# A change to a kernel

A Trainium2 kernel in raw Bass. Each change is traced through the code before it is run; then its result is given, and at the end why.

## The inputs

From the reference program:

~~~python
kernel_name = 'mk_dlrm_tower_d1_rec_r8_d5a166'
~~~

The reference program's inputs, by name, type and shape:

~~~text
dense_ctx: float32 [512, 16]
ids: int32 [512, 40]
tbl_0: float32 [125000, 64]
tbl_1: float32 [1000, 64]
tbl_2: float32 [1000, 64]
tbl_3: float32 [1250, 64]
tbl_4: float32 [1000, 64]
tbl_5: float32 [125000, 64]
tbl_6: float32 [12500, 64]
tbl_7: float32 [12500, 64]
tbl_8: float32 [12500, 64]
tbl_9: float32 [125000, 64]
tbl_10: float32 [12500, 64]
tbl_11: float32 [1000, 64]
tbl_12: float32 [1000, 64]
tbl_13: float32 [12500, 64]
tbl_14: float32 [1250, 64]
tbl_15: float32 [1250, 64]
tbl_16: float32 [1000, 64]
tbl_17: float32 [1000, 64]
tbl_18: float32 [1000, 64]
tbl_19: float32 [1250, 64]
tbl_20: float32 [12500, 64]
tbl_21: float32 [1000, 64]
tbl_22: float32 [1250, 64]
tbl_23: float32 [1250, 64]
tbl_24: float32 [1250, 64]
tbl_25: float32 [1250, 64]
tbl_26: float32 [1250, 64]
tbl_27: float32 [12500, 64]
tbl_28: float32 [1000, 64]
tbl_29: float32 [1250, 64]
tbl_30: float32 [1000, 64]
tbl_31: float32 [1000, 64]
tbl_32: float32 [1000, 64]
tbl_33: float32 [1250, 64]
tbl_34: float32 [1250, 64]
tbl_35: float32 [1250, 64]
tbl_36: float32 [1250, 64]
tbl_37: float32 [1250, 64]
tbl_38: float32 [1250, 64]
tbl_39: float32 [1000, 64]
W_top1: float32 [796, 512]
b_top1: float32 [512]
W_top2: float32 [512, 256]
b_top2: float32 [256]
W_top3: float32 [256, 1]
L0_rec_W: float32 [780, 64, 64]
~~~

## The kernel

This version passes the check below.

~~~python
from contextlib import ExitStack
import numpy as np
import concourse.bass as bass
from concourse import mybir
F32 = mybir.dt.float32
F32R = mybir.dt.float32r
I32 = mybir.dt.int32
ALU = mybir.AluOpType
ACT = mybir.ActivationFunctionType
P = 128
B, F, D = 512, 40, 64
BT = B // P
NPAIR = F // 2
ND = 16
N1, N2 = 512, 256
SEL_ROWS = 32
BANK_TILES = 64
CHUNK_STEPS = 8
SLOTS = 2 * CHUNK_STEPS
RAW, HL, STAT = 3, 2, 3
UB, PB = 3, 4
def plan():
    blocks = []
    for k in reversed(range(NPAIR)):
        steps = []
        for m in reversed(range(k + 1, NPAIR)):
            if k % 2 == 0 and m == k + 1:
                steps.append([(2 * k, (2 * m, 2 * m + 1), ("pair", m)), (2 * k + 1, (2 * k, 2 * m), ("even", k // 2))])
            else:
                steps.append([(2 * k + c, (2 * m, 2 * m + 1), ("pair", m)) for c in range(2)])
        if k % 2:
            steps.append([(2 * k + 1, (2 * k - 1, 2 * k), ("odd", k // 2))])
        blocks.append((k, steps))
    return blocks
BLOCKS = plan()
STEPS = [(k, n, st) for k, steps in BLOCKS for n, st in enumerate(steps)]
TILES = [(s, c) for s, (_, _, st) in enumerate(STEPS) for c in range(len(st))]
NS, NT = len(STEPS), len(TILES)
NCHUNK = NS // CHUNK_STEPS
NBANK = -(-NT // BANK_TILES)
LAST = NT - (NBANK - 1) * BANK_TILES
assert NS % CHUNK_STEPS == 0 and NT * 2 == F * (F - 1) // 2 and LAST % 3 == 0
def z_place(n):
    bank, i = divmod(n, BANK_TILES)
    q, across = (i % 4, 4) if bank < NBANK - 1 else (i % 3, 3)
    return bank, q, i // across
def z_groups():
    groups, n = [], 0
    while n < NT:
        w = 4 if n // BANK_TILES < NBANK - 1 else 3
        groups.append(list(range(n, n + w)))
        n += w
    return groups
GROUPS = z_groups()
def build(nc, dense_t, ids, tables, w_pairs, w1_main, w1_last, w1_dense, b1, w2, b2, w3, out):
    with ExitStack() as ctx:
        def sb(name, shape, dt=F32):
            return ctx.enter_context(nc.sbuf_tensor(name, shape, dt))
        def ps(name, shape):
            return ctx.enter_context(nc.psum_tensor(name, shape, F32))
        def sem(name):
            return ctx.enter_context(nc.semaphore(name))
        idx = sb("idx", [P, BT, F], I32)
        rows = sb("rows", [P, F * BT * D])
        rows_v = rows[:, :].rearrange("p (k q c d) -> p k q c d", k=NPAIR, q=BT, c=2)
        V = sb("V", [P, NPAIR, B])
        VX = sb("VX", [P, 2, B])
        xs = sb("xs", [P, 2, 2, B], F32R)
        X = sb("X", [P, 2, 2, 2, B], F32R)
        wraw = sb("wraw", [P, RAW, SLOTS * D])
        wh = sb("wh", [P, HL, SLOTS * D], F32R)
        wl = sb("wl", [P, HL, SLOTS * D], F32R)
        wst = sb("wst", [P, STAT, SLOTS, 2 * D], F32R)
        prod = sb("prod", [P, PB, 2, B])
        zT = sb("zT", [P, NBANK, B])
        ident = sb("ident", [P, P])
        sel = sb("sel", [P, 2 * SEL_ROWS - 2])
        b1_sb = sb("b1_sb", [P, N1 // P])
        b2_sb = sb("b2_sb", [P, N2 // P])
        w3_sb = sb("w3_sb", [P, N2 // P])
        y_sb = sb("y_sb", [1, B])
        mlp_fields = (NBANK * N1 + N1 // P * N2) // (BT * D)
        mlp = rows[:, (F - mlp_fields) * BT * D:]
        w1_sb = mlp[:, 0:NBANK * N1].rearrange("p (k n) -> p k n", k=NBANK)
        w2_sb = mlp[:, NBANK * N1:].rearrange("p (k n) -> p k n", k=N1 // P)
        mlp_pair = (F - mlp_fields) // 2
        h1 = prod[:, 0:2].rearrange("p a c b -> p (a c) b")
        h2 = prod[:, 2]
        U = [ps(f"U{i}", [P, 2, B]) for i in range(UB)]
        zp = ps("zp", [P, B])
        T = ps("T", [P, B])
        ids_in = sem("ids_in")
        small_in = sem("small_in")
        w_mlp_in = sem("w_mlp_in")
        ident0, ident_ready = sem("ident0"), sem("ident_ready")
        sel0, sel_ready = sem("sel0"), sem("sel_ready")
        w1_zeroed = sem("w1_zeroed")
        rows_in = [sem(f"rows_in{k}") for k in range(NPAIR)]
        transposed = sem("transposed")
        v_saved, t_saved = sem("v_saved"), sem("t_saved")
        vx_in = sem("vx_in")
        x_low = sem("x_low")
        x_in = [sem(f"x_in{i}") for i in range(2)]
        raw_in = [sem(f"raw_in{i}") for i in range(RAW)]
        w_high, w_low = sem("w_high"), sem("w_low")
        w_placed = sem("w_placed")
        u_done = sem("u_done")
        mult_done = sem("mult_done")
        z_done = sem("z_done")
        z_saved = sem("z_saved")
        h_done, h_saved = sem("h_done"), sem("h_saved")
        y_done, y_saved, y_out = sem("y_done"), sem("y_saved"), sem("y_out")
        order = [("T", NPAIR - 1)]
        s = 0
        for k, steps in BLOCKS:
            if k:
                order.append(("T", k - 1))
            for _ in steps:
                order.append(("U", s))
                s += 1
        last_step_of = {}
        for s, (k, _, _) in enumerate(STEPS):
            last_step_of[k] = s
        first_step_of = {k: last_step_of[k] - len(steps) + 1 for k, steps in BLOCKS}
        step_of_tile = [s for s, _ in TILES]
        first_tile = {}
        for n, (s, c) in enumerate(TILES):
            first_tile.setdefault(s, n)
        group_of_tile = {n: g for g, tiles in enumerate(GROUPS) for n in tiles}
        last_group_of_bank = {n // BANK_TILES: g for g, tiles in enumerate(GROUPS) for n in tiles}
        Z_LAG = 2
        def arrival(k):
            return NPAIR - 1 - k
        block = ctx.enter_context(nc.Block())
        @block.gpsimd
        def _(pool):
            pool.memset(ident[:, :], 0.0).then_inc(ident0, 1)
            pool.wait_ge(ident0, 1)
            pool.affine_select(out=ident[:, :], in_=ident[:, :], compare_op=ALU.not_equal, fill=1.0, base=0,
                               pattern=[[-1, P]], channel_multiplier=1).then_inc(ident_ready, 1)
            pool.wait_ge(ids_in, 16)
            for k in reversed(range(NPAIR)):
                for f in (2 * k, 2 * k + 1):
                    for q in range(BT):
                        pool.indirect_dma_start(rows_v[:, k, q, f % 2, :], None, tables[f],
                                                bass.IndirectOffsetOnAxis(ap=idx[:, q, f:f + 1], axis=0)
                                                ).then_inc(rows_in[k], 16)
            pool.wait_ge(transposed, arrival(mlp_pair) + 1)
            pool.memset(w1_sb[0:96, NBANK - 1, :], 0.0).then_inc(w1_zeroed, 1)
        @block.sync
        def _(sp):
            sp.dma_start(idx[:, :, :], ids.rearrange("(q p) f -> p q f", p=P)).then_inc(ids_in, 16)
            def load_raw(j):
                if j >= RAW:
                    sp.wait_ge(w_low, j - RAW + 1)
                    sp.wait_ge(w_placed, 4 * (j - RAW + 1))
                sp.dma_start(wraw[:, j % RAW, :], w_pairs[j]).then_inc(raw_in[j % RAW], 16)
            def spread_pair(k):
                a = arrival(k)
                sp.wait_ge(t_saved, a + 1)
                sp.wait_ge(x_low, a + 1)
                if a >= 2:
                    sp.wait_ge(u_done, last_step_of[k + 2] + 1)
                for c in range(2):
                    for half in range(2):
                        sp.dma_start(X[half * D:(half + 1) * D, a % 2, c].bitcast(F32),
                                     xs[c * D:(c + 1) * D, a % 2].bitcast(F32)).then_inc(x_in[a % 2], 16)
            def place_pairs(l):
                sp.wait_ge(v_saved, arrival(2 * l) + 1)
                if 2 * l + 2 < NPAIR:
                    sp.wait_ge(mult_done, last_step_of[2 * l + 2] + 1)
                for i in range(2):
                    sp.dma_start(VX[0:D, i, :], V[i * D:(i + 1) * D, 2 * l, :]).then_inc(vx_in, 16)
                    sp.dma_start(VX[D:P, i, :], V[0:D, 2 * l + 1, :]).then_inc(vx_in, 16)
            for j in range(RAW):
                load_raw(j)
            sp.dma_start(b1_sb[:, :], b1).then_inc(small_in, 16)
            sp.dma_start(b2_sb[:, :], b2).then_inc(small_in, 16)
            sp.dma_start(w3_sb[:, :], w3).then_inc(small_in, 16)
            sp.dma_start(zT[96:96 + ND, NBANK - 1, :], dense_t).then_inc(small_in, 16)
            load_raw(RAW)
            for what, x in order:
                if what == "T":
                    spread_pair(x)
                    if x % 2 == 0:
                        place_pairs(x // 2)
                if what == "U" and x % CHUNK_STEPS == 0 and x // CHUNK_STEPS + RAW + 1 < NCHUNK:
                    load_raw(x // CHUNK_STEPS + RAW + 1)
            sp.wait_ge(w1_zeroed, 1)
            sp.dma_start(w1_sb[:, 0:NBANK - 1, :], w1_main).then_inc(w_mlp_in, 16)
            for q in range(3):
                n = 2 * LAST // 3
                sp.dma_start(w1_sb[32 * q:32 * q + n, NBANK - 1, :], w1_last[q]).then_inc(w_mlp_in, 16)
            sp.dma_start(w1_sb[96:96 + ND, NBANK - 1, :], w1_dense).then_inc(w_mlp_in, 16)
            sp.dma_start(w2_sb, w2).then_inc(w_mlp_in, 16)
            sp.wait_ge(y_saved, 1)
            sp.dma_start(out.rearrange("b o -> o b"), y_sb[0:1, :]).then_inc(y_out, 16)
            sp.wait_ge(y_out, 16)
        @block.scalar
        def _(act):
            def split_high(j):
                act.wait_ge(raw_in[j % RAW], 16 * (j // RAW + 1))
                if j >= HL:
                    act.wait_ge(w_low, j - HL + 1)
                nc.scalar.copy(wh[:, j % HL, :], wraw[:, j % RAW, :]).then_inc(w_high, 1)
            def place(j, half, q, part):
                nc.scalar.copy(wst[half * D:(half + 1) * D, j % STAT, :, q * D:(q + 1) * D],
                               part[q * D:(q + 1) * D, :].rearrange("p (t e) -> p t e", e=D)).then_inc(w_placed, 1)
            def place_weights(j):
                if j >= STAT:
                    act.wait_ge(u_done, CHUNK_STEPS * (j - STAT + 1))
                for q in range(2):
                    place(j, q, q, wraw[:, j % RAW, :])
                act.wait_ge(w_low, j + 1)
                for q in range(2):
                    place(j, 1 - q, q, wl[:, j % HL, :].bitcast(F32))
            def save_transposes(k):
                a = arrival(k)
                act.wait_ge(transposed, a + 1)
                nc.scalar.copy(V[:, k, :], T[:, :]).then_inc(v_saved, 1)
                if a >= 2:
                    act.wait_ge(x_in[a % 2], 64 * (a // 2))
                nc.scalar.copy(xs[:, a % 2, 0, :], T[:, :]).then_inc(t_saved, 1)
            def save_z(bank):
                act.wait_ge(z_done, last_group_of_bank[bank] + 1)
                n = P if bank < NBANK - 1 else 96
                nc.scalar.copy(zT[0:n, bank, :], zp[0:n, :]).then_inc(z_saved, 1)
            for j in range(2):
                split_high(j)
            for j in range(2):
                place_weights(j)
            g, saved = 0, 0
            for what, x in order:
                if what == "T":
                    save_transposes(x)
                else:
                    if x % CHUNK_STEPS == 0 and x // CHUNK_STEPS + 2 < NCHUNK:
                        split_high(x // CHUNK_STEPS + 2)
                    if x % CHUNK_STEPS == 2 and x // CHUNK_STEPS + 2 < NCHUNK:
                        place_weights(x // CHUNK_STEPS + 2)
                    while g < len(GROUPS) and step_of_tile[GROUPS[g][-1]] <= x - Z_LAG:
                        g += 1
                    while saved < NBANK - 1 and last_group_of_bank[saved] < g:
                        save_z(saved)
                        saved += 1
            while saved < NBANK:
                save_z(saved)
                saved += 1
            act.wait_ge(small_in, 64)
            for n in range(N1 // P):
                act.wait_ge(h_done, n + 1)
                nc.scalar.activation(h1[:, n, :], U[n // 2][:, n % 2, :], ACT.Relu,
                                     bias=b1_sb[:, n:n + 1]).then_inc(h_saved, 1)
            for n in range(N2 // P):
                act.wait_ge(h_done, N1 // P + n + 1)
                nc.scalar.activation(h2[:, n, :], U[2][:, n, :], ACT.Relu,
                                     bias=b2_sb[:, n:n + 1]).then_inc(h_saved, 1)
            act.wait_ge(y_done, 1)
            nc.scalar.copy(y_sb[0:1, :], T[0:1, :]).then_inc(y_saved, 1)
        @block.vector
        def _(dve):
            def split_low(j):
                dve.wait_ge(w_high, j + 1)
                if j >= HL:
                    dve.wait_ge(w_placed, 4 * (j - HL + 1))
                nc.vector.tensor_tensor(wl[:, j % HL, :], wraw[:, j % RAW, :], wh[:, j % HL, :].bitcast(F32),
                                        ALU.subtract).then_inc(w_low, 1)
            def split_pair(k):
                a = arrival(k)
                dve.wait_ge(t_saved, a + 1)
                nc.vector.tensor_tensor(xs[:, a % 2, 1, :], V[:, k, :], xs[:, a % 2, 0, :].bitcast(F32),
                                        ALU.subtract).then_inc(x_low, 1)
            def multiply(s):
                k, n, st = STEPS[s]
                names = [kind for _, _, kind in st]
                dve.wait_ge(u_done, s + 1)
                if s >= PB:
                    old = s - PB
                    dve.wait_ge(z_done, group_of_tile[first_tile[old] + len(STEPS[old][2]) - 1] + 1)
                pairs = [m for name, m in names if name == "pair"]
                if pairs:
                    dve.wait_ge(v_saved, arrival(min(pairs)) + 1)
                for name, l in names:
                    if name != "pair":
                        dve.wait_ge(vx_in, 64 * (NPAIR // 2 - l))
                p, u = prod[:, s % PB], U[s % UB]
                if len(st) == 1:
                    last = nc.vector.tensor_tensor(p[:, 0, :], u[:, 0, :], VX[:, 1, :], ALU.mult)
                elif names[1][0] == "even":
                    nc.vector.tensor_tensor(p[:, 0, :], u[:, 0, :], V[:, names[0][1], :], ALU.mult)
                    last = nc.vector.tensor_tensor(p[:, 1, :], u[:, 1, :], VX[:, 0, :], ALU.mult)
                else:
                    m = names[0][1]
                    last = nc.vector.tensor_tensor(p[:, :, :], u[:, :, :],
                                                   V[:, m:m + 1, :].broadcast_to([P, 2, B]), ALU.mult)
                last.then_inc(mult_done, 1)
            nc.vector.memset(sel[:, :], 0.0).then_inc(sel0, 1)
            dve.wait_ge(sel0, 1)
            for q in range(2):
                nc.vector.memset(sel[q * D:(q + 1) * D, SEL_ROWS - 2 + q:SEL_ROWS - 1 + q], 1.0).then_inc(sel_ready, 1)
            for j in range(2):
                split_low(j)
            waiting = []
            for what, x in order:
                if what == "T":
                    waiting.append((x, 1))
                else:
                    multiply(x)
                    if x % CHUNK_STEPS == 0 and x // CHUNK_STEPS + 2 < NCHUNK:
                        split_low(x // CHUNK_STEPS + 2)
                    waiting = [(k, n - 1) for k, n in waiting]
                due = [k for k, n in waiting if n < 0 or what == "T" and (x == NPAIR - 1 or len(BLOCKS[arrival(x) - 1][1]) < 3)
                       or what == "U" and x == last_step_of[STEPS[x][0]]]
                for k in due:
                    split_pair(k)
                waiting = [(k, n) for k, n in waiting if k not in due]
        @block.tensor
        def _(pe):
            def transposes(k):
                a = arrival(k)
                if a == 0:
                    pe.wait_ge(ident_ready, 1)
                else:
                    pe.wait_ge(t_saved, a)
                pe.wait_ge(rows_in[k], 2 * BT * 16)
                for q in range(BT):
                    last = nc.tensor.transpose(T[:, q * P:(q + 1) * P],
                                               rows_v[:, k, q, :, :].rearrange("p c d -> p (c d)"), ident[:, :])
                last.then_inc(transposed, 1)
            def products(s):
                k, n, st = STEPS[s]
                a = arrival(k)
                chunk = s // CHUNK_STEPS
                if s % CHUNK_STEPS == 0:
                    pe.wait_ge(w_placed, 4 * (chunk + 1))
                if n == 0:
                    pe.wait_ge(x_in[a % 2], 64 * (a // 2 + 1))
                if s >= UB:
                    pe.wait_ge(mult_done, s - UB + 1)
                for c, (centre, _, _) in enumerate(st):
                    slot = 2 * (s % CHUNK_STEPS) + c
                    for part in range(2):
                        last = nc.tensor.matmul(U[s % UB][:, c, :], wst[:, chunk % STAT, slot, :],
                                                X[:, a % 2, centre % 2, part, :], start=part == 0, stop=part == 1)
                last.then_inc(u_done, 1)
            def sums(g):
                tiles = GROUPS[g]
                bank = tiles[0] // BANK_TILES
                pe.wait_ge(mult_done, step_of_tile[tiles[-1]] + 1)
                if g == 0:
                    pe.wait_ge(sel_ready, 2)
                if tiles[0] % BANK_TILES == 0 and bank:
                    pe.wait_ge(z_saved, bank)
                for n in tiles:
                    _, q, r = z_place(n)
                    s, c = TILES[n]
                    of_quadrant = [m for m in range(bank * BANK_TILES, min(NT, (bank + 1) * BANK_TILES))
                                   if z_place(m)[1] == q]
                    last = nc.tensor.matmul(zp[SEL_ROWS * q:SEL_ROWS * (q + 1), :],
                                            sel[:, SEL_ROWS - 2 - 2 * r:2 * SEL_ROWS - 2 - 2 * r],
                                            prod[:, s % PB, c, :], start=n == of_quadrant[0],
                                            stop=n == of_quadrant[-1])
                last.then_inc(z_done, 1)
            g = 0
            for what, x in order:
                if what == "T":
                    transposes(x)
                else:
                    products(x)
                    while g < len(GROUPS) and step_of_tile[GROUPS[g][-1]] <= x - Z_LAG:
                        sums(g)
                        g += 1
            while g < len(GROUPS):
                sums(g)
                g += 1
            pe.wait_ge(w_mlp_in, 16 * 6)
            pe.wait_ge(small_in, 64)
            pe.wait_ge(z_saved, NBANK - 1)
            pe.wait_ge(mult_done, NS)
            for n in range(N1 // P):
                for b in range(NBANK - 1):
                    nc.tensor.matmul(U[n // 2][:, n % 2, :], w1_sb[:, b, n * P:(n + 1) * P], zT[:, b, :],
                                     start=b == 0, stop=False)
            pe.wait_ge(z_saved, NBANK)
            for n in range(N1 // P):
                nc.tensor.matmul(U[n // 2][:, n % 2, :], w1_sb[0:96 + ND, NBANK - 1, n * P:(n + 1) * P],
                                 zT[0:96 + ND, NBANK - 1, :], start=False, stop=True).then_inc(h_done, 1)
            for n in range(N2 // P):
                for b in range(N1 // P):
                    if n == 0:
                        pe.wait_ge(h_saved, b + 1)
                    last = nc.tensor.matmul(U[2][:, n, :], w2_sb[:, b, n * P:(n + 1) * P], h1[:, b, :],
                                            start=b == 0, stop=b == N1 // P - 1)
                last.then_inc(h_done, 1)
            pe.wait_ge(t_saved, NPAIR)
            for b in range(N2 // P):
                pe.wait_ge(h_saved, N1 // P + b + 1)
                last = nc.tensor.matmul(T[0:1, :], w3_sb[:, b:b + 1], h2[:, b, :], start=b == 0,
                                        stop=b == N2 // P - 1)
            last.then_inc(y_done, 1)
def laid_out(inputs):
    W = np.asarray(inputs["L0_rec_W"])
    number = {pair: n for n, pair in enumerate(zip(*np.triu_indices(F, k=1)))}
    zeros = np.zeros((D, D), W.dtype)
    w = [[[zeros, zeros] for _ in range(SLOTS)] for _ in range(NCHUNK)]
    order = []
    for n, (s, c) in enumerate(TILES):
        centre, partners, _ = STEPS[s][2][c]
        for q, j in enumerate(partners):
            p = number[(min(centre, j), max(centre, j))]
            w[s // CHUNK_STEPS][2 * (s % CHUNK_STEPS) + c][q] = W[p] if centre < j else W[p].T
            order.append(p)
    w_pairs = np.array(w).transpose(0, 2, 3, 1, 4).reshape(NCHUNK, P, SLOTS * D)
    W1 = np.asarray(inputs["W_top1"])
    main = np.zeros((NBANK - 1, P), np.int64)
    last = np.zeros((3, 2 * LAST // 3), np.int64)
    for n in range(NT):
        bank, q, r = z_place(n)
        for half in range(2):
            p = order[2 * n + half]
            if bank < NBANK - 1:
                main[bank, SEL_ROWS * q + 2 * r + half] = p
            else:
                last[q, 2 * r + half] = p
    W2 = np.asarray(inputs["W_top2"])
    return {
        "dense_t": np.asarray(inputs["dense_ctx"]).T,
        "ids": np.asarray(inputs["ids"]),
        **{f"tbl_{f}": np.asarray(inputs[f"tbl_{f}"]) for f in range(F)},
        "w_pairs": w_pairs,
        "w1_main": W1[main].transpose(1, 0, 2),
        "w1_last": W1[last],
        "w1_dense": W1[F * (F - 1) // 2:],
        "b1": np.asarray(inputs["b_top1"]).reshape(N1 // P, P).T,
        "w2": W2.reshape(N1 // P, P, N2).transpose(1, 0, 2),
        "b2": np.asarray(inputs["b_top2"]).reshape(N2 // P, P).T,
        "w3": np.asarray(inputs["W_top3"]).reshape(N2 // P, P).T,
    }
def kernel(**inputs):
    import concourse.bacc as bacc
    from concourse.bass_utils import run_bass_kernel_spmd
    nc = bacc.Bacc("TRN2", target_bir_lowering=False, num_devices=1)
    arrays, aps = {}, {}
    for name, a in laid_out(inputs).items():
        a = np.ascontiguousarray(a)
        arrays[f"in_{name}"] = a
        aps[name] = nc.dram_tensor(f"in_{name}", a.shape, mybir.dt.from_np(a.dtype), kind="ExternalInput").ap()
    out = nc.dram_tensor("out_y", (B, 1), F32, kind="ExternalOutput").ap()
    tables = [aps.pop(f"tbl_{f}") for f in range(F)]
    build(nc, tables=tables, out=out, **aps)
    r = run_bass_kernel_spmd(nc, [arrays], core_ids=[0])
    return r.results[0]["out_y"]
~~~

## The check

Each version is built for the chip and then run in the instruction-level simulator with its race detector on. The run must end, and the outputs must be finite and agree with the reference within bounds. A version can fail by a data race, a semaphore race, a deadlock, NaN or inf, wrong values, a read of memory that it has not written, or a refusal by the build. The simulator fills memory that was never written with NaN and refuses most reads of bytes that still belong to an earlier tile.

## Change 1, to the kernel above

~~~diff
--- before.py
+++ after.py
@@ -15,31 +15,58 @@
 N1, N2 = 512, 256
 SEL_ROWS = 32
 BANK_TILES = 64
+STEP_TILES = 2
 CHUNK_STEPS = 8
 SLOTS = 2 * CHUNK_STEPS
 RAW, HL, STAT = 3, 2, 3
 UB, PB = 3, 4
+ROW_GROUPS = 16
+ROW_BLOCKS = range(0, 8)
+PER_BANK = P // (4 * STEP_TILES * 2)
+class Step:
+    def __init__(self, k, tiles):
+        self.k, self.tiles = k, tiles
+        self.group = self.i = None
 def plan():
-    blocks = []
+    steps, groups, left = [], 0, ROW_GROUPS
     for k in reversed(range(NPAIR)):
-        steps = []
-        for m in reversed(range(k + 1, NPAIR)):
-            if k % 2 == 0 and m == k + 1:
-                steps.append([(2 * k, (2 * m, 2 * m + 1), ("pair", m)), (2 * k + 1, (2 * k, 2 * m), ("even", k // 2))])
+        share = -(-left // (k - ROW_BLOCKS.start + 1)) if k in ROW_BLOCKS else 0
+        ms = list(range(k + 1, NPAIR))
+        mine = []
+        if k % 2 == 0:
+            ms = ms[1:]
+        while ms:
+            if share and len(ms) >= 4 and (len(steps) + len(mine)) % CHUNK_STEPS <= CHUNK_STEPS - 4:
+                for i in range(4):
+                    m = ms.pop(0)
+                    mine.append(Step(k, [(2 * k + c, (2 * m, 2 * m + 1), ("pair", m)) for c in range(2)]))
+                    mine[-1].group, mine[-1].i = groups, i
+                groups, share, left = groups + 1, share - 1, left - 1
             else:
-                steps.append([(2 * k + c, (2 * m, 2 * m + 1), ("pair", m)) for c in range(2)])
+                m = ms.pop(0)
+                mine.append(Step(k, [(2 * k + c, (2 * m, 2 * m + 1), ("pair", m)) for c in range(2)]))
         if k % 2:
-            steps.append([(2 * k + 1, (2 * k - 1, 2 * k), ("odd", k // 2))])
-        blocks.append((k, steps))
-    return blocks
-BLOCKS = plan()
-STEPS = [(k, n, st) for k, steps in BLOCKS for n, st in enumerate(steps)]
-TILES = [(s, c) for s, (_, _, st) in enumerate(STEPS) for c in range(len(st))]
-NS, NT = len(STEPS), len(TILES)
+            mine.append(Step(k, [(2 * k + 1, (2 * k - 1, 2 * k), ("odd", k // 2))]))
+        else:
+            m = k + 1
+            mine.append(Step(k, [(2 * k, (2 * m, 2 * m + 1), ("pair", m)),
+                                 (2 * k + 1, (2 * k, 2 * m), ("even", k // 2))]))
+        steps += mine
+    assert groups == ROW_GROUPS
+    return steps
+STEPS = plan()
+NS = len(STEPS)
 NCHUNK = NS // CHUNK_STEPS
+TILES = [(s, c) for s, st in enumerate(STEPS) if st.group is None for c in range(len(st.tiles))]
+NT = len(TILES)
+NROWBANK = ROW_GROUPS // PER_BANK
 NBANK = -(-NT // BANK_TILES)
+NZ = NBANK + NROWBANK
 LAST = NT - (NBANK - 1) * BANK_TILES
-assert NS % CHUNK_STEPS == 0 and NT * 2 == F * (F - 1) // 2 and LAST % 3 == 0
+assert NS % CHUNK_STEPS == 0 and ROW_GROUPS % PER_BANK == 0 and LAST % 3 == 0
+assert NT * 2 + ROW_GROUPS * 16 == F * (F - 1) // 2
+def z_index(bank):
+    return bank if bank < NBANK - 1 else NZ - 1
 def z_place(n):
     bank, i = divmod(n, BANK_TILES)
     q, across = (i % 4, 4) if bank < NBANK - 1 else (i % 3, 3)
@@ -72,17 +99,20 @@
         wl = sb("wl", [P, HL, SLOTS * D], F32R)
         wst = sb("wst", [P, STAT, SLOTS, 2 * D], F32R)
         prod = sb("prod", [P, PB, 2, B])
-        zT = sb("zT", [P, NBANK, B])
+        zb = sb("zb", [P, BT, NROWBANK * P])
+        half = sb("half", [P, 2, 16, D // 2])
+        quarter = sb("quarter", [P, 2, 16, D // 4])
+        zT = sb("zT", [P, NZ, B])
         ident = sb("ident", [P, P])
         sel = sb("sel", [P, 2 * SEL_ROWS - 2])
         b1_sb = sb("b1_sb", [P, N1 // P])
         b2_sb = sb("b2_sb", [P, N2 // P])
         w3_sb = sb("w3_sb", [P, N2 // P])
         y_sb = sb("y_sb", [1, B])
-        mlp_fields = (NBANK * N1 + N1 // P * N2) // (BT * D)
+        mlp_fields = 2 * -(-(NZ * N1 + N1 // P * N2) // (2 * BT * D))
         mlp = rows[:, (F - mlp_fields) * BT * D:]
-        w1_sb = mlp[:, 0:NBANK * N1].rearrange("p (k n) -> p k n", k=NBANK)
-        w2_sb = mlp[:, NBANK * N1:].rearrange("p (k n) -> p k n", k=N1 // P)
+        w1_sb = mlp[:, 0:NZ * N1].rearrange("p (k n) -> p k n", k=NZ)
+        w2_sb = mlp[:, NZ * N1:NZ * N1 + N1 // P * N2].rearrange("p (k n) -> p k n", k=N1 // P)
         mlp_pair = (F - mlp_fields) // 2
         h1 = prod[:, 0:2].rearrange("p a c b -> p (a c) b")
         h2 = prod[:, 2]
@@ -108,26 +138,33 @@
         mult_done = sem("mult_done")
         z_done = sem("z_done")
         z_saved = sem("z_saved")
+        halved, quartered = sem("halved"), sem("quartered")
+        row_summed = sem("row_summed")
+        r_transposed, r_saved = sem("r_transposed"), sem("r_saved")
         h_done, h_saved = sem("h_done"), sem("h_saved")
         y_done, y_saved, y_out = sem("y_done"), sem("y_saved"), sem("y_out")
+        last_step_of = {st.k: s for s, st in enumerate(STEPS)}
+        first_step_of = {st.k: s for s, st in reversed(list(enumerate(STEPS)))}
+        row_steps = [s for s, st in enumerate(STEPS) if st.group is not None]
+        row_number = {s: i for i, s in enumerate(row_steps)}
         order = [("T", NPAIR - 1)]
-        s = 0
-        for k, steps in BLOCKS:
-            if k:
-                order.append(("T", k - 1))
-            for _ in steps:
-                order.append(("U", s))
-                s += 1
-        last_step_of = {}
-        for s, (k, _, _) in enumerate(STEPS):
-            last_step_of[k] = s
-        first_step_of = {k: last_step_of[k] - len(steps) + 1 for k, steps in BLOCKS}
+        for s, st in enumerate(STEPS):
+            if s == first_step_of[st.k] and st.k:
+                order.append(("T", st.k - 1))
+            order.append(("U", s))
+            for bank in range(NROWBANK):
+                if s == row_steps[4 * PER_BANK * (bank + 1) - 1] + 5:
+                    order.append(("R", bank))
+        row_banks_in_order = [x for what, x in order if what == "R"]
+        order += [("R", bank) for bank in range(NROWBANK) if bank not in row_banks_in_order]
+        last_mlp_row_step = max(s for s in row_steps if max(STEPS[s - STEPS[s].i + 3].tiles[0][1]) // 2 >= mlp_pair)
         step_of_tile = [s for s, _ in TILES]
-        first_tile = {}
-        for n, (s, c) in enumerate(TILES):
-            first_tile.setdefault(s, n)
         group_of_tile = {n: g for g, tiles in enumerate(GROUPS) for n in tiles}
         last_group_of_bank = {n // BANK_TILES: g for g, tiles in enumerate(GROUPS) for n in tiles}
+        of_step = {}
+        for n, (s, c) in enumerate(TILES):
+            of_step[s] = n
+        R_LAG = 2
         Z_LAG = 2
         def arrival(k):
             return NPAIR - 1 - k
@@ -145,8 +182,18 @@
                         pool.indirect_dma_start(rows_v[:, k, q, f % 2, :], None, tables[f],
                                                 bass.IndirectOffsetOnAxis(ap=idx[:, q, f:f + 1], axis=0)
                                                 ).then_inc(rows_in[k], 16)
-            pool.wait_ge(transposed, arrival(mlp_pair) + 1)
-            pool.memset(w1_sb[0:96, NBANK - 1, :], 0.0).then_inc(w1_zeroed, 1)
+            for s in row_steps:
+                i = row_number[s]
+                p = prod[:, s % PB].rearrange("p a (n e) -> p (a n) e", e=D)
+                pool.wait_ge(mult_done, s + 1)
+                pool.tensor_tensor(half[:, i % 2], p[:, :, 0:D // 2], p[:, :, D // 2:D], ALU.add).then_inc(halved, 1)
+                pool.wait_ge(halved, i + 1)
+                if i >= 2:
+                    pool.wait_ge(row_summed, i - 1)
+                pool.tensor_tensor(quarter[:, i % 2], half[:, i % 2, :, 0:D // 4], half[:, i % 2, :, D // 4:D // 2],
+                                   ALU.add).then_inc(quartered, 1)
+                if s == last_mlp_row_step:
+                    pool.memset(w1_sb[0:96, NZ - 1, :], 0.0).then_inc(w1_zeroed, 1)
         @block.sync
         def _(sp):
             sp.dma_start(idx[:, :, :], ids.rearrange("(q p) f -> p q f", p=P)).then_inc(ids_in, 16)
@@ -177,7 +224,7 @@
             sp.dma_start(b1_sb[:, :], b1).then_inc(small_in, 16)
             sp.dma_start(b2_sb[:, :], b2).then_inc(small_in, 16)
             sp.dma_start(w3_sb[:, :], w3).then_inc(small_in, 16)
-            sp.dma_start(zT[96:96 + ND, NBANK - 1, :], dense_t).then_inc(small_in, 16)
+            sp.dma_start(zT[96:96 + ND, NZ - 1, :], dense_t).then_inc(small_in, 16)
             load_raw(RAW)
             for what, x in order:
                 if what == "T":
@@ -187,11 +234,11 @@
                 if what == "U" and x % CHUNK_STEPS == 0 and x // CHUNK_STEPS + RAW + 1 < NCHUNK:
                     load_raw(x // CHUNK_STEPS + RAW + 1)
             sp.wait_ge(w1_zeroed, 1)
-            sp.dma_start(w1_sb[:, 0:NBANK - 1, :], w1_main).then_inc(w_mlp_in, 16)
+            sp.dma_start(w1_sb[:, 0:NZ - 1, :], w1_main).then_inc(w_mlp_in, 16)
             for q in range(3):
                 n = 2 * LAST // 3
-                sp.dma_start(w1_sb[32 * q:32 * q + n, NBANK - 1, :], w1_last[q]).then_inc(w_mlp_in, 16)
-            sp.dma_start(w1_sb[96:96 + ND, NBANK - 1, :], w1_dense).then_inc(w_mlp_in, 16)
+                sp.dma_start(w1_sb[32 * q:32 * q + n, NZ - 1, :], w1_last[q]).then_inc(w_mlp_in, 16)
+            sp.dma_start(w1_sb[96:96 + ND, NZ - 1, :], w1_dense).then_inc(w_mlp_in, 16)
             sp.dma_start(w2_sb, w2).then_inc(w_mlp_in, 16)
             sp.wait_ge(y_saved, 1)
             sp.dma_start(out.rearrange("b o -> o b"), y_sb[0:1, :]).then_inc(y_out, 16)
@@ -224,7 +271,7 @@
             def save_z(bank):
                 act.wait_ge(z_done, last_group_of_bank[bank] + 1)
                 n = P if bank < NBANK - 1 else 96
-                nc.scalar.copy(zT[0:n, bank, :], zp[0:n, :]).then_inc(z_saved, 1)
+                nc.scalar.copy(zT[0:n, z_index(bank), :], zp[0:n, :]).then_inc(z_saved, 1)
             for j in range(2):
                 split_high(j)
             for j in range(2):
@@ -233,6 +280,9 @@
             for what, x in order:
                 if what == "T":
                     save_transposes(x)
+                elif what == "R":
+                    act.wait_ge(r_transposed, x + 1)
+                    nc.scalar.copy(zT[:, NBANK - 1 + x, :], T[:, :]).then_inc(r_saved, 1)
                 else:
                     if x % CHUNK_STEPS == 0 and x // CHUNK_STEPS + 2 < NCHUNK:
                         split_high(x // CHUNK_STEPS + 2)
@@ -271,20 +321,29 @@
                 nc.vector.tensor_tensor(xs[:, a % 2, 1, :], V[:, k, :], xs[:, a % 2, 0, :].bitcast(F32),
                                         ALU.subtract).then_inc(x_low, 1)
             def multiply(s):
-                k, n, st = STEPS[s]
-                names = [kind for _, _, kind in st]
+                st = STEPS[s]
                 dve.wait_ge(u_done, s + 1)
                 if s >= PB:
-                    old = s - PB
-                    dve.wait_ge(z_done, group_of_tile[first_tile[old] + len(STEPS[old][2]) - 1] + 1)
+                    if s - PB in row_number:
+                        dve.wait_ge(halved, row_number[s - PB] + 1)
+                    else:
+                        dve.wait_ge(z_done, group_of_tile[of_step[s - PB]] + 1)
+                p, u = prod[:, s % PB], U[s % UB]
+                if st.group is not None:
+                    m, q = STEPS[s - st.i].tiles[0][1][0] // 2, 2 * (st.i % 2)
+                    nc.vector.tensor_tensor(p.rearrange("p q (k n) -> p q k n", k=4),
+                                            u[:, :, :].rearrange("p q (k n) -> p q k n", k=4),
+                                            rows_v[:, m:m + 4, q:q + 2].rearrange("p k q c d -> p q k (c d)"),
+                                            ALU.mult).then_inc(mult_done, 1)
+                    return
+                names = [kind for _, _, kind in st.tiles]
                 pairs = [m for name, m in names if name == "pair"]
                 if pairs:
                     dve.wait_ge(v_saved, arrival(min(pairs)) + 1)
                 for name, l in names:
                     if name != "pair":
                         dve.wait_ge(vx_in, 64 * (NPAIR // 2 - l))
-                p, u = prod[:, s % PB], U[s % UB]
-                if len(st) == 1:
+                if len(names) == 1:
                     last = nc.vector.tensor_tensor(p[:, 0, :], u[:, 0, :], VX[:, 1, :], ALU.mult)
                 elif names[1][0] == "even":
                     nc.vector.tensor_tensor(p[:, 0, :], u[:, 0, :], V[:, names[0][1], :], ALU.mult)
@@ -294,6 +353,13 @@
                     last = nc.vector.tensor_tensor(p[:, :, :], u[:, :, :],
                                                    V[:, m:m + 1, :].broadcast_to([P, 2, B]), ALU.mult)
                 last.then_inc(mult_done, 1)
+            def sum_row_step(s):
+                st, i = STEPS[s], row_number[s]
+                at = 16 * st.group + 8 * (st.i // 2)
+                dve.wait_ge(quartered, i + 1)
+                nc.vector.tensor_reduce(zb[:, 2 * (st.i % 2):2 * (st.i % 2) + 2, at:at + 8],
+                                        quarter[:, i % 2].rearrange("p (q n) e -> p q n e", q=2),
+                                        mybir.AxisListType.X, ALU.add).then_inc(row_summed, 1)
             nc.vector.memset(sel[:, :], 0.0).then_inc(sel0, 1)
             dve.wait_ge(sel0, 1)
             for q in range(2):
@@ -304,13 +370,15 @@
             for what, x in order:
                 if what == "T":
                     waiting.append((x, 1))
-                else:
+                elif what == "U":
                     multiply(x)
+                    if x - R_LAG in row_number:
+                        sum_row_step(x - R_LAG)
                     if x % CHUNK_STEPS == 0 and x // CHUNK_STEPS + 2 < NCHUNK:
                         split_low(x // CHUNK_STEPS + 2)
                     waiting = [(k, n - 1) for k, n in waiting]
-                due = [k for k, n in waiting if n < 0 or what == "T" and (x == NPAIR - 1 or len(BLOCKS[arrival(x) - 1][1]) < 3)
-                       or what == "U" and x == last_step_of[STEPS[x][0]]]
+                due = [k for k, n in waiting if n < 0 or what == "T" and (x == NPAIR - 1 or last_step_of[x + 1] - first_step_of[x + 1] < 2)
+                       or what == "U" and x == last_step_of[STEPS[x].k]]
                 for k in due:
                     split_pair(k)
                 waiting = [(k, n) for k, n in waiting if k not in due]
@@ -322,27 +390,54 @@
                     pe.wait_ge(ident_ready, 1)
                 else:
                     pe.wait_ge(t_saved, a)
+                    if r_before[k]:
+                        pe.wait_ge(r_saved, r_before[k])
                 pe.wait_ge(rows_in[k], 2 * BT * 16)
                 for q in range(BT):
                     last = nc.tensor.transpose(T[:, q * P:(q + 1) * P],
                                                rows_v[:, k, q, :, :].rearrange("p c d -> p (c d)"), ident[:, :])
                 last.then_inc(transposed, 1)
             def products(s):
-                k, n, st = STEPS[s]
-                a = arrival(k)
-                chunk = s // CHUNK_STEPS
+                st = STEPS[s]
+                k, a, chunk = st.k, arrival(st.k), s // CHUNK_STEPS
                 if s % CHUNK_STEPS == 0:
                     pe.wait_ge(w_placed, 4 * (chunk + 1))
-                if n == 0:
+                if s == first_step_of[k]:
                     pe.wait_ge(x_in[a % 2], 64 * (a // 2 + 1))
                 if s >= UB:
                     pe.wait_ge(mult_done, s - UB + 1)
-                for c, (centre, _, _) in enumerate(st):
-                    slot = 2 * (s % CHUNK_STEPS) + c
-                    for part in range(2):
-                        last = nc.tensor.matmul(U[s % UB][:, c, :], wst[:, chunk % STAT, slot, :],
-                                                X[:, a % 2, centre % 2, part, :], start=part == 0, stop=part == 1)
+                if st.group is None:
+                    for c, (centre, _, _) in enumerate(st.tiles):
+                        for part in range(2):
+                            last = nc.tensor.matmul(U[s % UB][:, c, :],
+                                                    wst[:, chunk % STAT, 2 * (s % CHUNK_STEPS) + c, :],
+                                                    X[:, a % 2, centre % 2, part, :], start=part == 0, stop=part == 1)
+                else:
+                    c, first = st.i // 2, 2 * ((s - st.i) % CHUNK_STEPS)
+                    w = wst[:, chunk % STAT, first + c:first + c + 7:2, :]
+                    for i in range(2):
+                        q = 2 * (st.i % 2) + i
+                        for part in range(2):
+                            last = nc.tensor.matmul(U[s % UB][:, i, :], X[:, a % 2, c, part, q * P:(q + 1) * P], w,
+                                                    start=part == 0, stop=part == 1)
                 last.then_inc(u_done, 1)
+            def transpose_rows(bank):
+                pe.wait_ge(row_summed, 4 * PER_BANK * (bank + 1))
+                pe.wait_ge(t_saved, t_before[bank])
+                if bank:
+                    pe.wait_ge(r_saved, bank)
+                for q in range(BT):
+                    last = nc.tensor.transpose(T[:, q * P:(q + 1) * P], zb[:, q, bank * P:(bank + 1) * P],
+                                               ident[:, :])
+                last.then_inc(r_transposed, 1)
+            t_before, r_before, t, r = {}, {}, 0, 0
+            for what, x in order:
+                if what == "T":
+                    r_before[x] = r
+                    t += 1
+                elif what == "R":
+                    t_before[x] = t
+                    r += 1
             def sums(g):
                 tiles = GROUPS[g]
                 bank = tiles[0] // BANK_TILES
@@ -365,6 +460,8 @@
             for what, x in order:
                 if what == "T":
                     transposes(x)
+                elif what == "R":
+                    transpose_rows(x)
                 else:
                     products(x)
                     while g < len(GROUPS) and step_of_tile[GROUPS[g][-1]] <= x - Z_LAG:
@@ -376,15 +473,16 @@
             pe.wait_ge(w_mlp_in, 16 * 6)
             pe.wait_ge(small_in, 64)
             pe.wait_ge(z_saved, NBANK - 1)
+            pe.wait_ge(r_saved, NROWBANK)
             pe.wait_ge(mult_done, NS)
             for n in range(N1 // P):
-                for b in range(NBANK - 1):
+                for b in range(NZ - 1):
                     nc.tensor.matmul(U[n // 2][:, n % 2, :], w1_sb[:, b, n * P:(n + 1) * P], zT[:, b, :],
                                      start=b == 0, stop=False)
             pe.wait_ge(z_saved, NBANK)
             for n in range(N1 // P):
-                nc.tensor.matmul(U[n // 2][:, n % 2, :], w1_sb[0:96 + ND, NBANK - 1, n * P:(n + 1) * P],
-                                 zT[0:96 + ND, NBANK - 1, :], start=False, stop=True).then_inc(h_done, 1)
+                nc.tensor.matmul(U[n // 2][:, n % 2, :], w1_sb[0:96 + ND, NZ - 1, n * P:(n + 1) * P],
+                                 zT[0:96 + ND, NZ - 1, :], start=False, stop=True).then_inc(h_done, 1)
             for n in range(N2 // P):
                 for b in range(N1 // P):
                     if n == 0:
@@ -392,7 +490,6 @@
                     last = nc.tensor.matmul(U[2][:, n, :], w2_sb[:, b, n * P:(n + 1) * P], h1[:, b, :],
                                             start=b == 0, stop=b == N1 // P - 1)
                 last.then_inc(h_done, 1)
-            pe.wait_ge(t_saved, NPAIR)
             for b in range(N2 // P):
                 pe.wait_ge(h_saved, N1 // P + b + 1)
                 last = nc.tensor.matmul(T[0:1, :], w3_sb[:, b:b + 1], h2[:, b, :], start=b == 0,
@@ -403,25 +500,30 @@
     number = {pair: n for n, pair in enumerate(zip(*np.triu_indices(F, k=1)))}
     zeros = np.zeros((D, D), W.dtype)
     w = [[[zeros, zeros] for _ in range(SLOTS)] for _ in range(NCHUNK)]
-    order = []
-    for n, (s, c) in enumerate(TILES):
-        centre, partners, _ = STEPS[s][2][c]
-        for q, j in enumerate(partners):
-            p = number[(min(centre, j), max(centre, j))]
-            w[s // CHUNK_STEPS][2 * (s % CHUNK_STEPS) + c][q] = W[p] if centre < j else W[p].T
-            order.append(p)
+    product = {}
+    for s, st in enumerate(STEPS):
+        for c, (centre, partners, _) in enumerate(st.tiles):
+            for q, j in enumerate(partners):
+                p = number[(min(centre, j), max(centre, j))]
+                w[s // CHUNK_STEPS][2 * (s % CHUNK_STEPS) + c][q] = W[p] if centre < j else W[p].T
+                product[s, c, q] = p
     w_pairs = np.array(w).transpose(0, 2, 3, 1, 4).reshape(NCHUNK, P, SLOTS * D)
     W1 = np.asarray(inputs["W_top1"])
-    main = np.zeros((NBANK - 1, P), np.int64)
+    main = np.zeros((NZ - 1, P), np.int64)
     last = np.zeros((3, 2 * LAST // 3), np.int64)
-    for n in range(NT):
+    for n, (s, c) in enumerate(TILES):
         bank, q, r = z_place(n)
         for half in range(2):
-            p = order[2 * n + half]
             if bank < NBANK - 1:
-                main[bank, SEL_ROWS * q + 2 * r + half] = p
+                main[bank, SEL_ROWS * q + 2 * r + half] = product[s, c, half]
             else:
-                last[q, 2 * r + half] = p
+                last[q, 2 * r + half] = product[s, c, half]
+    for s, st in enumerate(STEPS):
+        if st.group is not None:
+            for c in range(2):
+                for half in range(2):
+                    bank, at = divmod(16 * st.group + 8 * c + 2 * st.i + half, P)
+                    main[NBANK - 1 + bank, at] = product[s, c, half]
     W2 = np.asarray(inputs["W_top2"])
     return {
         "dense_t": np.asarray(inputs["dense_ctx"]).T,
~~~

### Trace

1. The hunks, in order.
- Plan: `Step` objects, `ROW_GROUPS = 16`, `ROW_BLOCKS = range(0, 8)`. Groups of four steps leave `TILES`; `NT`, `NBANK` and `NZ` are recomputed.
- SBUF: `zb`, `half` and `quarter` are new. `zT` is sized by `NZ`, and `mlp_fields` is rounded to even.
- Semaphores: `halved`, `quartered`, `row_summed`, `r_transposed`, `r_saved`. `order` gains "R" entries, and `of_step` replaces `first_tile`.
- Pool: two adds per row step; the `w1_sb` memset moves behind `last_mlp_row_step`.
- Sync: indices move from `NBANK - 1` to `NZ - 1`.
- Scalar: `z_index` and the copy of `T` into `zT` for "R".
- Vector: new slot-reuse waits, the row multiply, `sum_row_step`, the `due` rule.
- Tensor: `r_before`, swapped operands for row steps, `transpose_rows`; the MLP waits on `r_saved`, and the final `t_saved` wait is dropped.
- Host: the `product` dictionary and the new `w1_main` rows.
- `z_place`, `z_groups` and `GROUPS` are not touched.

2. Plan by hand. Steps per block: k=19:1, 18:1, 17:3, 16:3, 15:5, 14:5, 13:7, 12:7, 11:9, 10:9, 9:11, 8:11, which makes 72. Then 13, 13, 15, 15, 17, 17, 19, 19 bring it to `NS = 200`, so `NCHUNK = 25`. At k=7, `share = ceil(16/8) = 2` and `ms` is 8..19. Position 72 % 8 = 0 takes a group (steps 72..75, m 8..11), and 76 % 8 = 4 takes another (76..79, m 12..15). Then `share` is 0, so steps 80..83 are ordinary pairs 16..19 and step 84 is the odd step. Continuing, the groups start at 88, 92, 98, 104, 113, 120, 128, 132, 145, 152, 162, 168, 184 and 188: 16 in all, so `assert groups == ROW_GROUPS` holds. `NT = 390 - 128 = 262`, `NBANK = 5`, `NROWBANK = 2`, `NZ = 7`, `LAST = 6`. The asserts hold.

3. Space per partition in bytes: idx 640, rows 40960, V 40960, VX 4096, xs 8192, X 16384, wraw 12288, wh 8192, wl 8192, wst 24576, prod 16384, zT 14336, zb 4096, half 4096, quarter 2048, ident 512, sel 248, biases and w3 32, y_sb 2048. The running sum ends at 208280. The Trainium skill's SBUF page gives 224 KiB less 16 KiB of scratch, about 208 KiB. About 4,500 bytes remain, so it fits. PSUM: U takes 6 banks, `zp` 1, `T` 1: 8.

4. Row matmul operands. For s=72, `first = 0`, `c = 0`, and `w = wst[:, 0, 0:7:2, :]` takes slots 0, 2, 4, 6, tile 0 of steps 72..75 (chunk 9, 9 % 3 = 0). The moving size is 4*128 = 512 columns and the output is one bank. The stationary `X[:, a % 2, c, part, q*P:(q+1)*P]` is 128 by 128. Both are F32R in SBUF. The contraction is the old one with the sides exchanged: both halves of X hold the centre, and `wst` has high and low parts in its row halves. Values are consistent.

5. Row multiply. `rows_v[:, m:m + 4, q:q + 2]` becomes [P, 2, 4, 128], matching `p` and `u` with three free dims. One input is PSUM, one SBUF, which the PSUM page allows. Are these rows loaded? `transposes(m)` waited `rows_in[m]` at 128 before PE issued these products, and Vector waits `u_done` at `s + 1`, so the order is transitive.

6. Pool adds. `p` merges to [P, 16, 64], the halves are 32 wide, and all operands are SBUF. `pool.wait_ge(halved, i + 1)` stands between the writer and reader of `half`. Is `quarter[:, i % 2]` reused early? `row_summed >= i - 1` covers the sum of i-2. For `half`, the wait `halved >= i` taken at i-1 is signalled by an instruction later in Pool's program than the quarter add of i-2, and each core keeps its own partitions. Closed.

7. Slot reuse of `prod`. The new wait is
`dve.wait_ge(z_done, group_of_tile[of_step[s - PB]] + 1)`
for an ordinary old step, and `halved` for a row step. PE's side is
`pe.wait_ge(mult_done, step_of_tile[tiles[-1]] + 1)`.
Groups are four consecutive tile numbers while `n // BANK_TILES < NBANK - 1`, that is for n < 256. Row steps no longer have tile numbers, so the question is whether one group can bridge a row run.

8. Tiles before step 72: 72 steps of two tiles, less one for each odd block 19, 17, 15, 13, 11, 9: 144 - 6 = 138. Step 71 is the even step of k=8 and holds tiles 136 and 137. The next ordinary step is 80, holding 138 and 139. 138 % 4 = 2, so `GROUPS[34] = [136, 137, 138, 139]`. Its last tile lies in step 80, and `sums(34)` waits `mult_done >= 81`.

9. First trips across the run. `multiply(72)` looks at step 68, tiles 130 and 131, group 32: `z_done >= 33`. Group 32 ends at step 68 and is issued after `products(70)`. `multiply(73)` looks at step 69, tiles 132 and 133, and `multiply(74)` at step 70, tiles 134 and 135. Both are group 33, ending at step 70 and issued after `products(72)`. `z_done` reaches 34 and these pass. `multiply(75)` looks at step 71: `of_step[71] = 137`, group 34, so it waits `z_done >= 35`.

10. Can anything else raise `z_done` to 35? Only `sums` increments it, once per group in order, so `sums(34)` is needed. PE issues that when `step_of_tile[139] = 80 <= x - 2`, at x = 82. Before that, `products(78)` waits `mult_done >= 76`, while Vector has completed multiplies 0..74, value 75. Even if `sums(34)` were reached, its own wait is 81. Vector waits for PE, and PE waits for the multiply Vector is holding. Pool then waits `mult_done >= 76` for row step 75. No schedule avoids the cycle.

11. Does a race come before it? Up to step 75 no "R" entry has run: the first comes five steps after `row_steps[31]`, which is step 123. `T` therefore keeps its old order. `split_pair`'s `due` test, `last_step_of[x + 1] - first_step_of[x + 1] < 2`, equals the old length below 3. VX reloads still follow `last_step_of[2 * l + 2]`, whose step is the even one as before. `sum_row_step(72)` follows `multiply(74)` and waits `quartered >= 1`, which Pool supplies.

12. Remaining places. `mlp_fields = 18` and `mlp_pair = 11`. The last group touching pairs 11 and up is the one at 188 (m 9..12), so the memset follows step 191 and its `mult_done`. `zb` columns 0..255 are all filled by `at = 16 * group + 8 * (i // 2)`, and the host's index uses the same formula. The dropped final `t_saved` wait is covered by `r_saved`, since bank 1's copy comes after every transpose save on Scalar. None of these closes before the hang.

13. Ranking. The circular wait between `multiply(75)` and `sums(34)` is certain and comes well before the row transposes and the MLP. Acceptance of the [4, 128] moving pattern against a 512-column output is a small remaining doubt on the build side. The forecast is a deadlock.

Verdict before the run: it deadlocks (chance of passing: 3 in 100).

### Result

The version deadlocked.

~~~text
DeadlockException: Deadlock detected!
simulate(): machine quiescent with 30 timeline(s) still parked — deadlock:
  core 0 I-1042: parked on SemWait { wait: SyncWait { sync_type: semaphore, id: 130, ant_name: Some("t_saved"), wait_mode: sem_ge_imm, wait_value: Some(15), wait_reg: None }, receive_overhead_ns: 0 }
  core 0 I-1307: parked on SemWait { wait: SyncWait { sync_type: semaphore, id: 141, ant_name: Some("u_done"), wait_mode: sem_ge_imm, wait_value: Some(80), wait_reg: None }, receive_overhead_ns: 8 }
  core 0 I-1846: parked on SemWait { wait: SyncWait { sync_type: semaphore, id: 143, ant_name: Some("z_done"), wait_mode: sem_ge_imm, wait_value: Some(35), wait_reg: None }, receive_overhead_ns: 7 }
[cut]
~~~

## Trying a fix

Steps 7 to 10 found it: the third printed wait, `z_done` at 35, is the one `multiply(75)` needs from `sums(34)`. Group [152..155], across steps 87 and 96, has the same slip. `z_groups` must split wherever consecutive tiles are more than one step apart.

~~~diff
--- before.py
+++ after.py
@@ -76,5 +76,8 @@
     while n < NT:
         w = 4 if n // BANK_TILES < NBANK - 1 else 3
-        groups.append(list(range(n, n + w)))
+        for m in range(n, n + w):
+            if m == n or TILES[m][0] > TILES[m - 1][0] + 1:
+                groups.append([])
+            groups[-1].append(m)
         n += w
     return groups
~~~

Group 34 becomes tiles 136 and 137, summed after `products(73)`, so `multiply(75)` gets its count. Every group now spans at most three adjacent steps, inside `PB = 4`. Bank edges, quadrants and start flags stay as they were, and all counts come from `GROUPS`. No memory is added. The remaining risk is a later fault hidden by the hang, in the row transposes, Pool adds or output layer, none of which recounting shows. Chance of passing: 88 in 100.

The patched version passed the check.

The run confirms that splitting in `z_groups` ends the hang and that no second fault shows in the check; the patched version was not run on a chip. The patch cures the fault. It splits some four-tile groups into smaller ones. The second group named in the try ends one step later than it says: of [152..155], tile 152 lies in step 87, tiles 153 and 154 in step 96, and tile 155 in step 97. Reordering steps in `plan` was another place. "all counts come from `GROUPS`" holds for `z_done`; `z_saved` counts banks.

## Why change 1 failed

The deciding rule comes from the code: a slot's release must not depend on a multiply that queues behind the waiting one. In the first kernel every step had numbered tiles, so a group never bridged steps far apart, and cutting the numbers into fours was safe. A chip would hang too, since the cycle is in the semaphore waits themselves.

The trace in hindsight. Steps 8 to 10 decided it and hold. Recounts of the 200 steps, the 16 group starts, 262 tiles and 208280 bytes agree.

The doubt in step 13 about the [4, 128] moving pattern is settled for the build and the simulator, since the failing version was built and parked past its first row products. The row transposes and the MLP were not reached in the failing version. The patched version leaves those lines alone and passes, which fits the closings in steps 5, 6, 11 and 12 but shows nothing about a chip.

To carry over. When a change takes some steps out of the numbering that a batched consumer groups by, recheck every group that spans the gap. Compare the step its last member needs with the step that reuses the ring slot (`PB` steps on, in `prod`) that its first member holds.
